# A change to a kernel

A Trainium2 kernel in raw Bass. Each change is traced through the code before it is run; then its result is given, and at the end why.

## The inputs

The reference program's inputs, by name, type and shape:

~~~text
x: float32 [64, 32, 128]
ctx_1024: float32 [64, 257, 128]
mask_Bx1xSxS2_ik1: int32 [64, 1, 32, 257]
L0_xattn_Wq: float32 [128, 128]
L0_xattn_bq: float32 [128]
L0_xattn_Wk: float32 [128, 128]
L0_xattn_bk: float32 [128]
L0_xattn_Wv: float32 [128, 128]
L0_xattn_bv: float32 [128]
L0_xattn_Wo: float32 [128, 128]
L0_xattn_bo: float32 [128]
L0_attn_Wqkv: float32 [128, 384]
L0_attn_bqkv: float32 [384]
L0_attn_W1p: float32 [128, 64]
L0_attn_W2p: float32 [128, 64]
L0_attn_plucker_scale: float32 [16]
L0_attn_Wout: float32 [128, 128]
L0_attn_bout: float32 [128]
L0_ffn_gate_w: float32 [8, 128]
L0_ffn_w13_weight: float32 [8, 512, 128]
L0_ffn_w2_weight: float32 [8, 128, 256]
L1_xattn_W_q: float32 [128, 128]
L1_xattn_b_q: float32 [128]
L1_xattn_W_k: float32 [128, 128]
L1_xattn_b_k: float32 [128]
L1_xattn_W_v: float32 [128, 128]
L1_xattn_b_v: float32 [128]
L1_xattn_W_o: float32 [128, 128]
L1_xattn_b_o: float32 [128]
L1_attn_W1: float32 [128, 384]
L1_attn_b1: float32 [384]
L1_attn_W2: float32 [128, 128]
L1_attn_b2: float32 [128]
L1_ffn_W_router: float32 [128, 8]
L1_ffn_b_router: float32 [8]
L1_ffn_W1: float32 [8, 128, 512]
L1_ffn_b1: float32 [8, 512]
L1_ffn_W2: float32 [8, 512, 128]
L1_ffn_b2: float32 [8, 128]
~~~

## The kernel

This version passes the check below. Parts that the changes do not touch are left out, as marked.

~~~python
from contextlib import ExitStack
import concourse.bass as bass
from concourse import mybir
F32 = mybir.dt.float32
I32 = mybir.dt.int32
ALU = mybir.AluOpType
ACT = mybir.ActivationFunctionType
X = mybir.AxisListType.X
B, S, SK, D = 64, 32, 257, 128
H, DH = 16, 8
GB = 4
NG = B // GB
J = 4
NGR = H // J
U = GB * NGR
KM = 256
E_N = 8
F0, F1 = 256, 512
EPS = 1e-5
BIG = 1e9
LOWEST = 3.0e38
STREAMS = 2
CONST = {}
_at = 0
for _n, _w in (("ident", 128), ("head_q", 4), ("head_qn", 4), ("quad", 4), ("fold", 32), ("causal0", 32),
               ("tril", 32), ("causal1", 32), ("order8", 128), ("order4", 32), ("tail_block", 512),
               ("jmat", 96), ("head_p", 4), ("group_p", 4), ("half", 1), ("mhalf", 1), ("eps", 1)):
    CONST[_n] = (_at, _at + _w)
    _at += _w
NCONST = _at
BCOL = {n: k for k, n in enumerate(("bq0", "bk0", "bv0", "bq1", "bk1", "bv1",
                                    "sq0", "sk0", "sv0", "sq1", "sk1", "sv1", "plucker"))}
NBCOL = len(BCOL) + 4 * E_N
BROW = {"o0": 0, "so0": 128, "o1": 256, "so1": 384, "router": 512}
NBROW = 520
def stream_steps(s):
    out = [("mask", s, 0, 0)]
    out += [("kproj", s, l, c) for l in range(2) for c in range(2)]
    out += [("vproj", s, 0, c) for c in range(4)]
    out += [("kvtail", s, 0, 0)]
    for l in range(2):
        out += [("ln", s, l, 0), ("lnT", s, l, 0), ("qproj", s, l, 0)]
        lead = 4
        for w in range(U // 2 + 3):
            if w < U // 2:
                out += [("scores", s, l, 2 * w), ("scores", s, l, 2 * w + 1)]
            if 1 <= w <= U // 2:
                out += [("ptrans", s, l, w - 1)]
            if 2 <= w <= U // 2 + 1:
                out += [("pv", s, l, w - 2)]
            if w == U // 2:
                out += [("tailT", s, l, 0)]
        out += [("tailV", s, l, 0), ("norm", s, l, 0), ("oT", s, l, 0), ("oproj", s, l, 0)]
        out += [("ln", s, l, 1), ("lnT", s, l, 1), ("qk", s, l, 0), ("vrep", s, l, 0)]
        if l == 0:
            out += [("lines", s, l, 0), ("linesT", s, l, 0), ("jlines", s, l, 0)]
        out += [("sscore", s, l, 0), ("sptrans", s, l, 0), ("spv", s, l, 0),
                ("norm", s, l, 1), ("oT", s, l, 1), ("oproj", s, l, 1)]
        out += [("ln", s, l, 2), ("lnT", s, l, 2), ("route", s, l, 0)]
        for e in range(E_N + 1):
            if e < E_N:
                out += [("up", s, l, e)]
            if e:
                out += [("down", s, l, e - 1)]
        if l == 1:
            out += [("wT", s, l, 0), ("wb2", s, l, 0)]
    out += [("store", s, 0, 0)]
    return out
FILLS = ("kproj", "vproj", "kvtail", "lnT", "qproj", "scores", "ptrans", "tailT", "oT", "oproj", "qk", "vrep",
         "lines", "linesT", "jlines", "sscore", "sptrans", "route", "up", "down", "wT", "wb2")
STEP_TIME = {"mask": 0.1, "kproj": 0.85, "vproj": 0.85, "kvtail": 0.4, "ln": 1.2, "lnT": 0.8, "qproj": 1.4,
             "scores": 0.45, "ptrans": 0.25, "pv": 0.45, "tailT": 0.6, "tailV": 0.5, "norm": 1.0, "oT": 1.0,
             "oproj": 0.8, "qk": 1.8, "vrep": 0.9, "lines": 3.0, "linesT": 1.0, "jlines": 1.0, "sscore": 4.0,
             "sptrans": 1.2, "spv": 0.9, "route": 3.0, "up": 0.9, "down": 0.3, "wT": 0.6, "wb2": 0.4, "store": 0.1}
LAG = 22.0
def build_order():
    timed = []
    for s in range(STREAMS):
        t = s * LAG
        for k, step in enumerate(stream_steps(s)):
            timed.append((t, s, k, step))
            t += STEP_TIME[step[0]]
    return [step for _, _, _, step in sorted(timed)]
WCOL = {}
_at = 0
for _n, _w in (("q0", 128), ("k0", 128), ("q1", 128), ("k1", 128), ("v01", 256), ("o0", 128), ("o1", 128),
# ... lines 87 to 90 left out
WSQ = _at
SETUP_LOADS = 5
EXPERT_LOADS = 4
def perceiver(nc, x_d, ctx_d, mask_d, wsq_d, w13_d, w2a_d, w1_d, w2b_d, const_d, bcol_d, brow_d, b2_d, out_d):
    order = build_order()
# ... lines 96 to 98 left out
    before = {}
    last = [None] * ring
    fills = [step for step in order if step[0] in FILLS]
    for n, step in enumerate(fills):
        bank_of[step] = n % ring
        before[step] = last[n % ring]
        last[n % ring] = step
    with ExitStack() as ctx:
        def sb(name, shape, dt=F32):
            return ctx.enter_context(nc.sbuf_tensor(name, shape, dt))
        def each(name, shape, dt=F32):
            return [sb(f"{name}{s}", shape, dt) for s in range(STREAMS)]
        def sem(name):
            return ctx.enter_context(nc.semaphore(name))
        def sems(name):
            return [sem(f"{name}{s}") for s in range(STREAMS)]
        bank = [ctx.enter_context(nc.psum_tensor(f"bank{k}", [128, 512], F32)) for k in range(ring)]
        attn_out = [ctx.enter_context(nc.psum_tensor(f"attn_out{s}", [128, 512], F32)) for s in range(STREAMS)]
        cst = sb("cst", [128, NCONST])
        bcol = sb("bcol", [128, NBCOL])
        brow = sb("brow", [128, NBROW])
# ... lines 120 to 126 left out
        def c(name, rows=128):
            a, b = CONST[name]
            return cst[0:rows, a:b]
        def w(name):
            a, b = WCOL[name]
            return wsq[:, a:b]
        def bc(name, rows=128):
            return bcol[0:rows, BCOL[name]:BCOL[name] + 1]
        ident = c("ident")
# ... lines 136 to 143 left out
        KT = each("KT", [128, 2, GB, SK])
        V = each("V", [128, 2 * GB, 2, 128])
# ... lines 146 to 151 left out
        xn = each("xn", [128, D])
        xnT = each("xnT", [128, D])
        qs = each("qs", [128, 256])
        BQ = each("BQ", [128, GB, J, S])
        P = each("P", [128, U, SK])
        def over_weights(s, k, rows, *shape):
            names = "a b c"[:2 * len(shape) - 1]
            sizes = dict(zip(names.split(), shape))
            return (P[s][0:rows, :, :].rearrange("p u k -> p (u k)")[:, 512 * k:512 * k + 512]
                    .rearrange(f"p ({names}) -> p {names}", **sizes))
        xnR = [over_weights(s, 0, 128, GB, NGR, S) for s in range(STREAMS)]
        KB = [over_weights(s, 1, 128, GB, NGR, S) for s in range(STREAMS)]
        VB = [over_weights(s, 2, 128, GB, NGR, 32) for s in range(STREAMS)]
        sS = [over_weights(s, 3, 128, U, S) for s in range(STREAMS)]
        sP = [over_weights(s, 4, 128, U, S) for s in range(STREAMS)]
        LQ = [over_weights(s, 5, 96, GB, J, S) for s in range(STREAMS)]
        LK = [over_weights(s, 6, 96, GB, NGR, S) for s in range(STREAMS)]
# ... lines 169 to 173 left out
        PT = each("PT", [128, 2, 512])
        tT = each("tT", [U, 128])
        On = each("On", [128, 512])
        OT = each("OT", [128, 128])
# ... lines 178 to 186 left out
        sc = each("sc", [128, E_N])
        sc2 = each("sc2", [128, E_N])
        col = each("col", [128, 4])
# ... lines 190 to 194 left out
        HT = PT
# ... lines 196 to 200 left out
        kT_done, v_done, kvtail_done, vtail_done = sems("kT_done"), sems("v_done"), sems("kvtail_done"), sems("vtail_done")
        stats_done, mean_done, eps_done, rstd_done = sems("stats_done"), sems("mean_done"), sems("eps_done"), sems("rstd_done")
        xn_done, xnT_done, xnR_done = sems("xn_done"), sems("xnT_done"), sems("xnR_done")
        q_done, qk_done, bq_done, kb_done, vb_done = sems("q_done"), sems("qk_done"), sems("bq_done"), sems("kb_done"), sems("vb_done")
        max_done, exp_done = sems("max_done"), sems("exp_done")
        pt_act, pt_vec, pv_done, tail_done = sems("pt_act"), sems("pt_vec"), sems("pv_done"), sems("tail_done")
        attn_done, rsum_done, wsel_done, on_done, oT_done = (
            sems("attn_done"), sems("rsum_done"), sems("wsel_done"), sems("on_done"), sems("oT_done"))
# ... lines 209 to 211 left out
        soft, sexp_done, spt_done = sems("softmax_step"), sems("sexp_done"), sems("spt_done")
        route_step, gate_exp, comb_done, comT_done = sems("route_step"), sems("gate_exp"), sems("comb_done"), sems("comT_done")
# ... lines 214 to 216 left out
        def at(i, l, n, k):
            return i * (2 * n) + (l * n + k)
        def wait(eng, semaphore, value):
            if not (isinstance(value, int) and value <= 0):
                eng.wait_ge(semaphore, value)
        def fill_count(step):
            n = fills.index(step)
            return n // ring + 1, (len(fills) - 1 - n % ring) // ring + 1
        def wait_full(eng, i, step):
            k, n = fill_count(step)
            eng.wait_ge(bank_full[bank_of[step]], i * n + k)
        def read(step):
            kind, s, l, m = step
            return {
                "kproj": (kT_done[s], 4, 2 * l + m + 1), "vproj": (v_done[s], 4, m + 1),
                "kvtail": (kvtail_done[s], 3, 3), "lnT": (xnT_done[s], 6, 3 * l + m + 1),
                "qproj": (q_done[s], 2, l + 1),
                "scores": (max_done[s], 2 * U, m + 1) if l == 0 else (exp_done[s], 2 * U, U + m + 1),
                "ptrans": (pt_act[s] if m % 2 else pt_vec[s], U // 2, l * U // 4 + m // 2 + 1),
                "tailT": (tail_done[s], 2, l + 1), "oT": (oT_done[s], 4, 2 * l + m + 1),
                "oproj": (x_done[s], 21, 10 * l + m + 1), "qk": (qk_done[s], 2, l + 1),
                "vrep": (vb_done[s], 2, l + 1), "lines": (p4_done[s], 1, 1), "linesT": (lT_done[s], 1, 1),
                "jlines": (lq_done[s], 2, 2), "sscore": (soft[s], 7, 1 + 3 * l),
                "sptrans": (spt_done[s], 2, l + 1), "route": (route_step[s], ROUTE_N, 1 + l * ROUTE_0),
                "up": ((h_vec[s], 12, m + 1) if l == 0 else (h_act[s], 4, m // 2 + 1) if m % 2 else
                       (h_vec[s], 12, 8 + m // 2 + 1)),
                "down": (x_done[s], 21, 10 * l + 3 + m), "wT": (comT_done[s], 1, 1), "wb2": (x_done[s], 21, 21),
            }[kind]
        def pt_ready(i, s, l, m):
            semaphore, n, k = read(("ptrans", s, l, m))
            return semaphore, i * n + k
        def wait_empty(eng, i, step):
            if before[step] is not None:
                semaphore, n, k = read(before[step])
                eng.wait_ge(semaphore, i * n + k)
            else:
                semaphore, n, k = read(last[bank_of[step]])
                wait(eng, semaphore, i * n)
        @block.sync
        def _(sp):
            for dst, src in ((cst[:, :], const_d), (bcol[:, :], bcol_d), (brow[:, :], brow_d), (wsq[:, :], wsq_d),
                             (b2[:, :], b2_d)):
                sp.dma_start(dst, src).then_inc(constants_in, 16)
            def load(i):
                for s in range(STREAMS):
                    wait(sp, xpb_done[s], i * 4)
                    sp.dma_start(xin[s][:, :], x_d[i * STREAMS + s]).then_inc(x_in[s], 16)
                    wait(sp, kvtail_done[s], i * 3)
                    wait(sp, v_done[s], i * 4)
                    wait(sp, kT_done[s], i * 4)
                    sp.dma_start(ctxT[s][:, :], ctx_d[i * STREAMS + s]).then_inc(ctx_in[s], 16)
                    wait(sp, max_done[s], i * (2 * U) - U)
                    for j in range(J):
                        sp.dma_start(maskb[s][32 * j:32 * j + 32, :, :],
                                     mask_d[i * STREAMS + s].rearrange("b q k -> q b k")).then_inc(mask_in[s], 16)
            load(0)
            for dst, src in ((w13[:, :, :], w13_d), (w2a[:, :, :, :], w2a_d), (w1[:, :, :], w1_d),
                             (w2b[:, :, :, :], w2b_d)):
                sp.dma_start(dst, src).then_inc(experts_in, 16)
            def store(i):
                for s in range(STREAMS):
                    sp.wait_ge(x_done[s], i * 21 + 21)
                    sp.dma_start(out_d[i * STREAMS + s], xs[s][:, :]).then_inc(x_out[s], 16)
            with sp.Fori(1, turns) as i:
                load(i)
                store(i - 1)
            store(turns - 1)
            for s in range(STREAMS):
                sp.wait_ge(x_out[s], turns * 16)
        @block.gpsimd
        def _(pool):
            pool.wait_ge(constants_in, 16 * SETUP_LOADS)
            nc.gpsimd.tensor_scalar(jscaled[:, :], c("jmat", 96), bc("plucker", 96), None,
                                    ALU.mult).then_inc(jscaled_done, 1)
            def taken():
                pool.sem_inc(pool_took, 1)
            def turn(i):
                for kind, s, l, m in order:
                    if kind == "mask":
                        pool.wait_ge(mask_in[s], i * 64 + 64)
                        taken()
                        nc.gpsimd.tensor_scalar(mbias[s], maskb[s][:, :, :], 0, BIG, ALU.is_equal,
                                                ALU.mult).then_inc(mask_bias[s], 1)
                    elif kind == "ln":
                        pool.wait_ge(mean_done[s], at(i, l, 3, m + 1))
                        nc.gpsimd.tensor_tensor(veps[s][:, :], mv[s][:, 1:2], c("eps"), ALU.add).then_inc(eps_done[s], 1)
                        pool.wait_ge(eps_done[s], at(i, l, 3, m + 1))
                        nc.gpsimd.tensor_tensor(rstd[s][:, :], veps[s][:, :], c("mhalf"),
                                                ALU.pow).then_inc(rstd_done[s], 1)
                        if m < 2:
                            src = xin[s] if (l, m) == (0, 0) else xs[s]
                            row = BROW[("o" if m == 0 else "so") + str(l)]
                            nc.gpsimd.tensor_tensor(xpb[s][:, :], src[:, :], brow[:, row:row + D],
                                                    ALU.add).then_inc(xpb_done[s], 1)
                    elif kind == "lnT" and m == 1:
                        pool.wait_ge(xnT_done[s], at(i, l, 3, 2))
                        taken()
                        nc.gpsimd.tensor_copy(xnR[s][:, :, :, :],
                                              xnT[s][:, :].rearrange("p (b s) -> p b s", b=GB).unsqueeze(2)
                                              .broadcast_to((128, GB, NGR, S))).then_inc(xnR_done[s], 1)
                    elif kind == "lines":
                        pool.wait_ge(p4_done[s], i + 1)
                        nc.gpsimd.tensor_tensor(pa[s][:, :], p4[s][:, 0, :], p4[s][:, 1, :],
                                                ALU.mult).then_inc(lines_step[s], 1)
                        nc.gpsimd.tensor_tensor(pb[s][:, :], p4[s][:, 2, :], p4[s][:, 3, :],
                                                ALU.mult).then_inc(lines_step[s], 1)
                        pool.wait_ge(lines_step[s], i * 6 + 2)
                        nc.gpsimd.tensor_tensor(ln6[s][:, :], pa[s][:, :], pb[s][:, :],
                                                ALU.subtract).then_inc(lines_step[s], 1)
                        pool.wait_ge(lines_step[s], i * 6 + 3)
                        nc.gpsimd.tensor_tensor(lsq[s][:, :], ln6[s][:, :], ln6[s][:, :],
                                                ALU.mult).then_inc(lines_step[s], 1)
                        pool.wait_ge(lss_done[s], i + 1)
                        nc.gpsimd.tensor_tensor(lnn[s][:, :], lss[s][:, :], c("half").broadcast_to((128, H)),
                                                ALU.pow).then_inc(lines_step[s], 1)
                        pool.wait_ge(lrn_done[s], i * 2 + 2)
                        nc.gpsimd.tensor_tensor(pa[s][:, :].rearrange("p (h c) -> p h c", c=6),
                                                ln6[s][:, :].rearrange("p (h c) -> p h c", c=6),
                                                lrn[s][:, :].unsqueeze(2).broadcast_to((128, H, 6)),
                                                ALU.mult).then_inc(lines_step[s], 1)
            turn(0)
            with pool.Fori(1, turns) as i:
                turn(i)
        @block.tensor
        def _(pe):
            pe.wait_ge(constants_in, 16 * SETUP_LOADS)
            pe.wait_ge(jscaled_done, 1)
            def turn(i):
                for step in order:
# ... lines 346 to 366 left out
                    elif kind == "lnT":
                        pe.wait_ge(xn_done[s], at(i, l, 3, m + 1))
                        nc.tensor.transpose(ps[:, 0:128], xn[s][:, :], ident).then_inc(full, 1)
                    elif kind == "qproj":
                        pe.wait_ge(xnT_done[s], at(i, l, 3, 1))
                        nc.tensor.matmul(ps[:, 0:128], w(f"q{l}"), xnT[s][:, :], start=True,
                                         stop=True).then_inc(full, 1)
                    elif kind == "scores":
                        b, g = divmod(m, NGR)
                        if m == 0:
                            pe.wait_ge(bq_done[s], at(i, l, 2, 1))
                            pe.wait_ge(kT_done[s], i * 4 + 4)
                            pe.wait_ge(kvtail_done[s], i * 3 + 3)
                        a = 32 * g
                        nc.tensor.matmul(ps[:, 0:SK], BQ[s][a:a + 32, b, :, :], KT[s][a:a + 32, l, b, :],
                                         start=True, stop=True).then_inc(full, 1)
                    elif kind == "ptrans":
                        pe.wait_ge(exp_done[s], at(i, l, U, 2 * m + 2))
# ... lines 385 to 435 left out
                    elif kind == "linesT":
                        pe.wait_ge(lines_step[s], i * 6 + 6)
                        nc.tensor.transpose(ps[0:96, 0:128], pa[s][:, :], ident).then_inc(full, 1)
                    elif kind == "jlines":
                        pe.wait_ge(lT_done[s], i + 1)
                        nc.tensor.matmul(ps[0:96, 0:128], jscaled[:, :], lT[s][:, :], start=True,
                                         stop=True).then_inc(full, 1)
                    elif kind == "sscore":
                        pe.wait_ge(bq_done[s], at(i, l, 2, 2))
                        pe.wait_ge(kb_done[s], at(i, l, 1, 1))
                        if l == 0:
                            pe.wait_ge(lq_done[s], i * 2 + 2)
# ... lines 448 to 468 left out
                    elif kind == "route":
                        pe.wait_ge(xnT_done[s], at(i, l, 3, 3))
                        nc.tensor.matmul(ps[:, 0:E_N], xnT[s][:, :], w(f"gate{l}"), start=True,
                                         stop=True).then_inc(full, 1)
                    elif kind == "up":
                        if isinstance(i, int) and m == 0:
                            pe.wait_ge(experts_in, 16 * EXPERT_LOADS)
                        wt = w13 if l == 0 else w1
                        for k in range(4):
# ... lines 478 to 482 left out
                        semaphore, n, k = read(("up", s, l, m))
# ... lines 484 to 499 left out
        def _(act):
            act.wait_ge(constants_in, 16 * SETUP_LOADS)
            def turn(i):
                for step in order:
# ... lines 504 to 506 left out
                    if kind == "kproj":
                        wait_full(act, i, step)
                        nc.scalar.activation(KT[s][:, l, 2 * m:2 * m + 2, 0:KM],
                                             ps[:, :].rearrange("p (b k) -> p b k", b=2), ACT.Identity,
                                             bias=bc(f"bk{l}")).then_inc(kT_done[s], 1)
                    elif kind == "lnT":
                        wait_full(act, i, step)
                        nc.scalar.copy(xnT[s][:, :], ps[:, 0:128]).then_inc(xnT_done[s], 1)
                    elif kind == "qproj":
                        wait_full(act, i, step)
                        nc.scalar.activation(qs[s][:, 0:128], ps[:, 0:128], ACT.Identity,
                                             bias=bc(f"bq{l}")).then_inc(q_done[s], 1)
                    elif kind == "scores":
                        act.wait_ge(max_done[s], at(i, l, U, m + 1))
                        if l == 0:
                            nc.scalar.activation(P[s][:, m, :], P[s][:, m, :], ACT.Exp, bias=nmax[s][:, m:m + 1],
# ... lines 523 to 583 left out
        def _(dve):
            dve.wait_ge(constants_in, 16 * SETUP_LOADS)
            def taken():
                dve.sem_inc(dve_took, 1)
            def ranks(i, s, start, src, n, const):
                a = src.unsqueeze(1).broadcast_to((128, n, n))
                b = src.unsqueeze(2).broadcast_to((128, n, n))
                cm = cmp8[s][:, 0:n, :, 0:n]
                nc.vector.tensor_tensor(cm[:, :, 0, :], a, b, ALU.is_ge)
                nc.vector.tensor_tensor(cm[:, :, 1, :], a, b, ALU.is_gt).then_inc(route_step[s], 1)
                dve.wait_ge(route_step[s], start + 1)
                nc.vector.tensor_tensor(cm, cm, c(const).rearrange("p (e a f) -> p e a f", e=n, a=2),
                                        ALU.mult).then_inc(route_step[s], 1)
                dve.wait_ge(route_step[s], start + 2)
                nc.vector.tensor_reduce(rank[s][:, 0:n], cm, mybir.AxisListType.XY, ALU.add).then_inc(route_step[s], 1)
                dve.wait_ge(route_step[s], start + 3)
            def turn(i):
                for step in order:
# ... lines 602 to 636 left out
                    elif kind == "lnT":
                        src = xin[s] if (l, m) == (0, 0) else xs[s]
                        dve.wait_ge(rstd_done[s], at(i, l, 3, m + 1))
                        nc.vector.tensor_scalar(xn[s][:, :], src[:, :], mv[s][:, 0:1], rstd[s][:, 0:1], ALU.subtract,
                                                ALU.mult).then_inc(xn_done[s], 1)
                    elif kind == "qproj" or kind == "qk":
                        cross = kind == "qproj"
                        dve.wait_ge(*((q_done[s], at(i, l, 1, 1)) if cross else (qk_done[s], at(i, l, 1, 1))))
                        hq = c("head_qn" if cross and l == 0 else "head_q")
                        nc.vector.tensor_tensor(
                            BQ[s][:, :, :, :],
                            qs[s][:, 0:128].rearrange("p (b s) -> p b s", b=GB).unsqueeze(2).broadcast_to((128, GB, J, S)),
                            hq.unsqueeze(1).unsqueeze(3).broadcast_to((128, GB, J, S)),
                            ALU.mult).then_inc(bq_done[s], 1)
                        if not cross:
                            nc.vector.tensor_tensor(
                                KB[s][:, :, :, :],
                                qs[s][:, 128:256].rearrange("p (b s) -> p b s", b=GB).unsqueeze(2)
                                .broadcast_to((128, GB, NGR, S)),
                                c("quad").unsqueeze(1).unsqueeze(3).broadcast_to((128, GB, NGR, S)),
                                ALU.mult).then_inc(kb_done[s], 1)
                    elif kind == "scores":
                        wait_full(dve, i, step)
                        if l == 0:
# ... lines 661 to 695 left out
                    elif kind == "oproj":
                        wait_full(dve, i, step)
                        dve.wait_ge(xpb_done[s], at(i, l, 2, m + 1))
                        if (l, m) == (0, 0):
                            wait(dve, x_out[s], i * 16)
                        nc.vector.tensor_tensor(xs[s][:, :], ps[:, 0:128], xpb[s][:, :], ALU.add).then_inc(x_done[s], 1)
                    elif kind == "vrep":
                        wait_full(dve, i, step)
                        nc.vector.tensor_tensor(VB[s][:, :, :, :], ps[:, :].rearrange("p (b g f) -> p b g f", b=GB, g=NGR),
                                                c("quad").unsqueeze(1).unsqueeze(3).broadcast_to((128, GB, NGR, 32)),
                                                ALU.mult).then_inc(vb_done[s], 1)
                    elif kind == "lines":
                        dve.wait_ge(lines_step[s], i * 6 + 4)
                        nc.vector.tensor_reduce(lss[s][:, :], lsq[s][:, :].rearrange("p (h c) -> p h c", c=6), X,
                                                ALU.add).then_inc(lss_done[s], 1)
                        dve.wait_ge(lines_step[s], i * 6 + 5)
                        nc.vector.tensor_scalar(lnn[s][:, :], lnn[s][:, :], 1e-12, None, ALU.max).then_inc(lrn_done[s], 1)
                        dve.wait_ge(lrn_done[s], i * 2 + 1)
                        nc.vector.reciprocal(lrn[s][:, :], lnn[s][:, :]).then_inc(lrn_done[s], 1)
# ... lines 715 to 751 left out
                    elif kind == "route":
                        wait_full(dve, i, step)
                        base = i * ROUTE_N + l * ROUTE_0
                        if l == 0:
                            nc.vector.tensor_reduce(col[s][:, 0:1], ps[:, 0:E_N], X, ALU.max,
                                                    negate=True).then_inc(route_step[s], 1)
                            dve.wait_ge(gate_exp[s], at(i, l, 1, 1))
                            nc.vector.tensor_reduce(col[s][:, 1:2], sc2[s][:, :], X, ALU.add).then_inc(route_step[s], 1)
                            dve.wait_ge(route_step[s], base + 2)
                            nc.vector.reciprocal(col[s][:, 2:3], col[s][:, 1:2]).then_inc(route_step[s], 1)
                            dve.wait_ge(route_step[s], base + 3)
                            nc.vector.tensor_scalar(sc[s][:, :], sc2[s][:, :], col[s][:, 2:3], None,
                                                    ALU.mult).then_inc(route_step[s], 1)
                            dve.wait_ge(route_step[s], base + 4)
                            nc.vector.tensor_reduce(gs[s][:, :], sc[s][:, :].rearrange("p (g e) -> p g e", e=2), X,
                                                    ALU.max).then_inc(route_step[s], 1)
# ... lines 768 to 772 left out
                            nc.vector.tensor_tensor(sc[s][:, :].rearrange("p (g e) -> p g e", e=2),
                                                    sc[s][:, :].rearrange("p (g e) -> p g e", e=2),
                                                    gs[s][:, :].unsqueeze(2).broadcast_to((128, 4, 2)),
                                                    ALU.mult).then_inc(route_step[s], 1)
                            dve.wait_ge(route_step[s], base + 10)
                            ranks(i, s, base + 10, sc[s][:, :], E_N, "order8")
                            nxt = base + 13
                            weights = sc[s]
                        else:
                            nc.vector.tensor_tensor(sc[s][:, :], ps[:, 0:E_N],
                                                    brow[:, BROW["router"]:BROW["router"] + E_N],
                                                    ALU.add).then_inc(route_step[s], 1)
                            dve.wait_ge(route_step[s], base + 1)
                            nc.vector.tensor_reduce(col[s][:, 0:1], sc[s][:, :], X, ALU.max,
                                                    negate=True).then_inc(route_step[s], 1)
                            ranks(i, s, base + 2, sc[s][:, :], E_N, "order8")
                            dve.wait_ge(gate_exp[s], at(i, l, 1, 1))
                            nxt = base + 5
                            weights = sc2[s]
# ... lines 792 to 837 left out
ROUTE_0, ROUTE_N = 17, 17 + 9
def constants():
    import numpy as np
    k = np.zeros((128, NCONST), np.float32)
    p = np.arange(128)
    def put(name, value):
        a, b = CONST[name]
        value = np.asarray(value, np.float32)
        k[0:value.shape[0], a:b] = value.reshape(value.shape[0], -1)
    put("ident", np.eye(128))
    own = ((p % 32)[:, None] // DH == np.arange(J)) / np.sqrt(np.float32(DH))
    put("head_q", own)
    put("head_qn", -own)
    put("quad", p[:, None] // 32 == np.arange(4))
    put("fold", p[:, None] % 32 == np.arange(32))
    tril = (np.arange(S)[None, :] <= (p % 32)[:, None]).astype(np.float32)
# ... lines 854 to 870 left out
def kernel(**inputs):
# ... lines 872 to 895 left out
    brow = np.broadcast_to(np.concatenate([a["L0_xattn_bo"], a["L0_attn_bout"], a["L1_xattn_b_o"], a["L1_attn_b2"],
                                           a["L1_ffn_b_router"]])[None, :], (128, NBROW))
# ... lines 898 to 912 left out
    aps = [nc.dram_tensor(f"{n}_in", v.shape, mybir.dt.from_np(v.dtype), kind="ExternalInput").ap() for n, v in arrays.items()]
    out = nc.dram_tensor("out", (NG, GB * S, D), F32, kind="ExternalOutput").ap()
# ... lines 915 to 918 left out
~~~

## The check

Each version is built for the chip and then run in the instruction-level simulator with its race detector on. The run must end, and the outputs must be finite and agree with the reference within bounds. A version can fail by a data race, a semaphore race, a deadlock, NaN or inf, wrong values, a read of memory that it has not written, or a refusal by the build. The simulator fills memory that was never written with NaN and refuses most reads of bytes that still belong to an earlier tile. The race detector takes semaphore waits and drains, with what follows from them, as order. Queue order serves between TensorE's matmuls and transposes, except in the row-tile case below; on another engine it does not order a compute instruction's write after an earlier compute instruction's read, whatever the distance. It also counts as data races, when nothing orders them, two engines on one PSUM bank and 32-partition quadrant, reads included; two matmuls from different row tiles of one tiling mode into one bank and quadrant; and two Pool instructions in which different Q7 cores both read or both write the same 16 partitions, the cores being counted from each operand's start partition. A wait on an engine's compute instruction covers its earlier compute instructions. Most reads of SBUF or PSUM bytes last written under another tensor's name are refused, padding included.

## Change 1, to the kernel above

~~~diff
--- before.py
+++ after.py
@@ -22,7 +22,7 @@
 STREAMS = 2
 CONST = {}
 _at = 0
-for _n, _w in (("ident", 128), ("head_q", 4), ("head_qn", 4), ("quad", 4), ("fold", 32), ("causal0", 32),
+for _n, _w in (("ident", 128), ("head_q", 4), ("head_x0", 16), ("head_x1", 16), ("quad", 4), ("fold", 32), ("causal0", 32),
                ("tril", 32), ("causal1", 32), ("order8", 128), ("order4", 32), ("tail_block", 512),
                ("jmat", 96), ("head_p", 4), ("group_p", 4), ("half", 1), ("mhalf", 1), ("eps", 1)):
     CONST[_n] = (_at, _at + _w)
@@ -33,54 +33,128 @@
 NBCOL = len(BCOL) + 4 * E_N
 BROW = {"o0": 0, "so0": 128, "o1": 256, "so1": 384, "router": 512}
 NBROW = 520
+def step_parts(kind, l, m):
+    return {
+        "mask": (("pool", 1.9), ("dve", 1.2)), "kproj": (("pe", .86), ("act", .6)), "vproj": (("pe", .86), ("dve", .65)),
+        "kvtail": (("pe", .4), ("dve", 1.7)), "ln": (("dve", .4), ("pool", 1.1)),
+        "lnT": (("dve", .3), ("pe", .11), ("act", .2 if m != 1 else .8)),
+        "qproj": (("pe", .22), ("act", .3)), "bq": (("pool", .95),), "scores": (("pe", .43), ("dve", .42), ("act", .5)),
+        "ptrans": (("pe", .43), ("act", .5) if m % 2 else ("dve", .65)), "pv": (("pe", .86),),
+        "tailT": (("pe", .11), ("act", .2)), "tailV": (("pe", .86),),
+        "norm": (("dve", .95 if m == 0 else 1.6),), "oT": (("pe", .43), ("act", .3)),
+        "oproj": (("pe", .22), ("dve", .25)), "qk": (("pe", .43), ("act", .55), ("dve", 1.3)),
+        "vrep": (("pe", .86), ("dve", .65)), "lines": (("pe", .65), ("act", .4), ("pool", 1.5)),
+        "linesN": (("dve", .2), ("pool", 3.0)), "linesU": (("dve", .3), ("pool", .35)),
+        "linesT": (("pe", .11), ("act", .2), ("dve", .65)), "jlines": (("pe", .22), ("dve", .65)),
+        "sscore": (("pe", .86 * (2 - l)), ("dve", 1.9 + .6 * l), ("act", .55)), "sptrans": (("pe", .43), ("act", .5)),
+        "spv": (("pe", .86),), "route": (("pe", .11), ("dve", .2), ("act", .1)), "pick": (("dve", 2.0 - l),),
+        "up": ((("pe", .86), ("act", .4), ("dve", .8)) if l == 0 else
+               (("pe", .86), ("act", 1.0)) if m % 2 else (("pe", .86), ("dve", 1.05))),
+        "down": (("pe", .43 * (l + 1)), ("dve", .3)), "wT": (("pe", .11), ("act", .2)),
+        "wb2": (("pe", .22), ("dve", .25)),
+    }[kind]
 def stream_steps(s):
-    out = [("mask", s, 0, 0)]
-    out += [("kproj", s, l, c) for l in range(2) for c in range(2)]
-    out += [("vproj", s, 0, c) for c in range(4)]
-    out += [("kvtail", s, 0, 0)]
+    needs = {}
+    def add(step, *after):
+        needs[(step[0], s, *step[1:])] = [(x[0], s, *x[1:]) for x in after]
+    add(("mask", 0, 0))
+    last = None
     for l in range(2):
-        out += [("ln", s, l, 0), ("lnT", s, l, 0), ("qproj", s, l, 0)]
-        lead = 4
-        for w in range(U // 2 + 3):
-            if w < U // 2:
-                out += [("scores", s, l, 2 * w), ("scores", s, l, 2 * w + 1)]
-            if 1 <= w <= U // 2:
-                out += [("ptrans", s, l, w - 1)]
-            if 2 <= w <= U // 2 + 1:
-                out += [("pv", s, l, w - 2)]
-            if w == U // 2:
-                out += [("tailT", s, l, 0)]
-        out += [("tailV", s, l, 0), ("norm", s, l, 0), ("oT", s, l, 0), ("oproj", s, l, 0)]
-        out += [("ln", s, l, 1), ("lnT", s, l, 1), ("qk", s, l, 0), ("vrep", s, l, 0)]
+        for m in range(2):
+            add(("kproj", l, m), *([last] if last else []))
+            last = ("kproj", l, m)
+    for m in range(4):
+        add(("vproj", 0, m), *([("vproj", 0, m - 1)] if m else []))
+    add(("kvtail", 0, 0))
+    for l in range(2):
+        add(("ln", l, 0), *([("down", 0, E_N - 1)] if l else []))
+        add(("lnT", l, 0), ("ln", l, 0))
+        add(("qproj", l, 0), ("lnT", l, 0))
+        for b in range(GB):
+            add(("bq", l, b), ("bq", l, b - 1) if b else ("qproj", l, 0),
+                *([("scores", l, NGR * (b - 1) - 1)] if b > 1 else []))
+        for u in range(U):
+            add(("scores", l, u), ("bq", l, u // NGR), *([("scores", l, u - 1)] if u else
+                                    [("kproj", l, 1), ("kvtail", 0, 0), ("mask", 0, 0)]))
+        for w in range(U // 2):
+            add(("ptrans", l, w), ("scores", l, 2 * w + 1), *([("ptrans", l, w - 1)] if w else []),
+                *([("pv", l, w - 2)] if w > 1 else []))
+            add(("pv", l, w), ("ptrans", l, w), *([("pv", l, w - 1)] if w else [("vproj", 0, 3)]))
+        add(("tailT", l, 0), ("scores", l, U - 1))
+        add(("tailV", l, 0), ("tailT", l, 0), ("pv", l, U // 2 - 1))
+        for m in range(2):
+            add(("norm", l, m), ("tailV", l, 0) if m == 0 else ("spv", l, 0))
+            add(("oT", l, m), ("norm", l, m))
+            add(("oproj", l, m), ("oT", l, m))
+            add(("ln", l, m + 1), ("oproj", l, m))
+            add(("lnT", l, m + 1), ("ln", l, m + 1))
+        add(("qk", l, 0), ("lnT", l, 1))
+        add(("vrep", l, 0), ("lnT", l, 1))
         if l == 0:
-            out += [("lines", s, l, 0), ("linesT", s, l, 0), ("jlines", s, l, 0)]
-        out += [("sscore", s, l, 0), ("sptrans", s, l, 0), ("spv", s, l, 0),
-                ("norm", s, l, 1), ("oT", s, l, 1), ("oproj", s, l, 1)]
-        out += [("ln", s, l, 2), ("lnT", s, l, 2), ("route", s, l, 0)]
-        for e in range(E_N + 1):
-            if e < E_N:
-                out += [("up", s, l, e)]
-            if e:
-                out += [("down", s, l, e - 1)]
-        if l == 1:
-            out += [("wT", s, l, 0), ("wb2", s, l, 0)]
-    out += [("store", s, 0, 0)]
-    return out
+            for step, before in (("lines", "lnT"), ("linesN", "lines"), ("linesU", "linesN"), ("linesT", "linesU"),
+                                 ("jlines", "linesT")):
+                add((step, 0, 0), (before, 0, 1 if before == "lnT" else 0))
+        add(("sscore", l, 0), ("qk", l, 0), *([("jlines", 0, 0)] if l == 0 else []))
+        add(("sptrans", l, 0), ("sscore", l, 0))
+        add(("spv", l, 0), ("sptrans", l, 0), ("vrep", l, 0))
+        add(("route", l, 0), ("lnT", l, 2))
+        add(("pick", l, 0), ("route", l, 0))
+        for e in range(E_N):
+            add(("up", l, e), *([("up", l, e - 1)] if e else [("lnT", l, 2)]), *([("down", l, e - 2)] if e > 1 else []))
+            add(("down", l, e), ("up", l, e), *([("down", l, e - 1)] if e else [("pick", l, 0)]))
+    add(("wT", 1, 0), ("pick", 1, 0))
+    add(("wb2", 1, 0), ("wT", 1, 0), ("down", 1, E_N - 1))
+    return needs
 FILLS = ("kproj", "vproj", "kvtail", "lnT", "qproj", "scores", "ptrans", "tailT", "oT", "oproj", "qk", "vrep",
          "lines", "linesT", "jlines", "sscore", "sptrans", "route", "up", "down", "wT", "wb2")
-STEP_TIME = {"mask": 0.1, "kproj": 0.85, "vproj": 0.85, "kvtail": 0.4, "ln": 1.2, "lnT": 0.8, "qproj": 1.4,
-             "scores": 0.45, "ptrans": 0.25, "pv": 0.45, "tailT": 0.6, "tailV": 0.5, "norm": 1.0, "oT": 1.0,
-             "oproj": 0.8, "qk": 1.8, "vrep": 0.9, "lines": 3.0, "linesT": 1.0, "jlines": 1.0, "sscore": 4.0,
-             "sptrans": 1.2, "spv": 0.9, "route": 3.0, "up": 0.9, "down": 0.3, "wT": 0.6, "wb2": 0.4, "store": 0.1}
-LAG = 22.0
+LAG = 15.0
+HOP = 0.08
 def build_order():
-    timed = []
+    needs = {}
     for s in range(STREAMS):
-        t = s * LAG
-        for k, step in enumerate(stream_steps(s)):
-            timed.append((t, s, k, step))
-            t += STEP_TIME[step[0]]
-    return [step for _, _, _, step in sorted(timed)]
+        needs |= stream_steps(s)
+    took = {x: sum(t + HOP for _, t in step_parts(x[0], x[2], x[3])) for x in needs}
+    behind = {}
+    follow = {x: [] for x in needs}
+    for x, before in needs.items():
+        for y in before:
+            follow[y].append(x)
+    def chain(x):
+        if x not in behind:
+            behind[x] = took[x] + max((chain(y) for y in follow[x]), default=0.0)
+        return behind[x]
+    free_from = {"pe": 0.0, "dve": 0.0, "act": 0.0, "pool": 0.0}
+    ends, read, order = {}, [], []
+    while len(order) < len(needs):
+        best = None
+        for x, before in needs.items():
+            if x in ends or any(y not in ends for y in before):
+                continue
+            t = max([ends[y] for y in before], default=0.0)
+            parts = step_parts(x[0], x[2], x[3])
+            start = max(t, free_from[parts[0][0]])
+            if parts[0][0] != "pe" and "pe" in dict(parts):
+                start = max(start + parts[0][1], free_from["pe"])
+            if x[0] in FILLS and len(read) >= 8 - STREAMS:
+                start = max(start, read[-(8 - STREAMS)])
+            late = max(start, free_from["pe"])
+            key = (late - free_from["pe"] > SLACK and late, -(chain(x) - LAG * x[1]), x[1], late)
+            if best is None or key < best[0]:
+                best = (key, x, t)
+        _, x, t = best
+        for engine, dur in step_parts(x[0], x[2], x[3]):
+            t = max(t, free_from[engine])
+            if engine == "pe" and x[0] in FILLS and len(read) >= 8 - STREAMS:
+                t = max(t, read[-(8 - STREAMS)])
+            t += dur
+            free_from[engine] = t
+            t += HOP
+        ends[x] = t
+        if x[0] in FILLS:
+            read.append(t)
+        order.append(x)
+    return order
+SLACK = 0.1
 WCOL = {}
 _at = 0
 for _n, _w in (("q0", 128), ("k0", 128), ("q1", 128), ("k1", 128), ("v01", 256), ("o0", 128), ("o1", 128),
@@ -152,7 +226,8 @@
         xn = each("xn", [128, D])
         xnT = each("xnT", [128, D])
         qs = each("qs", [128, 256])
-        BQ = each("BQ", [128, GB, J, S])
+        BX = each("BX", [128, 2, H, S])
+        BQ = [t[:, 0, :, :].rearrange("p (b j) s -> p b j s", b=GB) for t in BX]
         P = each("P", [128, U, SK])
         def over_weights(s, k, rows, *shape):
             names = "a b c"[:2 * len(shape) - 1]
@@ -202,6 +277,7 @@
         stats_done, mean_done, eps_done, rstd_done = sems("stats_done"), sems("mean_done"), sems("eps_done"), sems("rstd_done")
         xn_done, xnT_done, xnR_done = sems("xn_done"), sems("xnT_done"), sems("xnR_done")
         q_done, qk_done, bq_done, kb_done, vb_done = sems("q_done"), sems("qk_done"), sems("bq_done"), sems("kb_done"), sems("vb_done")
+        bx_done = sems("bx_done")
         max_done, exp_done = sems("max_done"), sems("exp_done")
         pt_act, pt_vec, pv_done, tail_done = sems("pt_act"), sems("pt_vec"), sems("pv_done"), sems("tail_done")
         attn_done, rsum_done, wsel_done, on_done, oT_done = (
@@ -229,7 +305,7 @@
             kind, s, l, m = step
             return {
                 "kproj": (kT_done[s], 4, 2 * l + m + 1), "vproj": (v_done[s], 4, m + 1),
-                "kvtail": (kvtail_done[s], 3, 3), "lnT": (xnT_done[s], 6, 3 * l + m + 1),
+                "kvtail": (kvtail_done[s], 3, 3), "lnT": (xnT_done[s], 6, 3 * l + m + 1) if m != 1 else (xnR_done[s], 2, l + 1),
                 "qproj": (q_done[s], 2, l + 1),
                 "scores": (max_done[s], 2 * U, m + 1) if l == 0 else (exp_done[s], 2 * U, U + m + 1),
                 "ptrans": (pt_act[s] if m % 2 else pt_vec[s], U // 2, l * U // 4 + m // 2 + 1),
@@ -237,7 +313,7 @@
                 "oproj": (x_done[s], 21, 10 * l + m + 1), "qk": (qk_done[s], 2, l + 1),
                 "vrep": (vb_done[s], 2, l + 1), "lines": (p4_done[s], 1, 1), "linesT": (lT_done[s], 1, 1),
                 "jlines": (lq_done[s], 2, 2), "sscore": (soft[s], 7, 1 + 3 * l),
-                "sptrans": (spt_done[s], 2, l + 1), "route": (route_step[s], ROUTE_N, 1 + l * ROUTE_0),
+                "sptrans": (spt_done[s], 2, l + 1), "route": (gate_exp[s], 2, l + 1),
                 "up": ((h_vec[s], 12, m + 1) if l == 0 else (h_act[s], 4, m // 2 + 1) if m % 2 else
                        (h_vec[s], 12, 8 + m // 2 + 1)),
                 "down": (x_done[s], 21, 10 * l + 3 + m), "wT": (comT_done[s], 1, 1), "wb2": (x_done[s], 21, 21),
@@ -251,7 +327,7 @@
                 eng.wait_ge(semaphore, i * n + k)
             else:
                 semaphore, n, k = read(last[bank_of[step]])
-                wait(eng, semaphore, i * n)
+                wait(eng, semaphore, i * n - (n - k))
         @block.sync
         def _(sp):
             for dst, src in ((cst[:, :], const_d), (bcol[:, :], bcol_d), (brow[:, :], brow_d), (wsq[:, :], wsq_d),
@@ -308,12 +384,13 @@
                             row = BROW[("o" if m == 0 else "so") + str(l)]
                             nc.gpsimd.tensor_tensor(xpb[s][:, :], src[:, :], brow[:, row:row + D],
                                                     ALU.add).then_inc(xpb_done[s], 1)
-                    elif kind == "lnT" and m == 1:
-                        pool.wait_ge(xnT_done[s], at(i, l, 3, 2))
-                        taken()
-                        nc.gpsimd.tensor_copy(xnR[s][:, :, :, :],
-                                              xnT[s][:, :].rearrange("p (b s) -> p b s", b=GB).unsqueeze(2)
-                                              .broadcast_to((128, GB, NGR, S))).then_inc(xnR_done[s], 1)
+                    elif kind == "bq":
+                        pool.wait_ge(q_done[s], at(i, l, 1, 1))
+                        if m > 1:
+                            pool.wait_ge(max_done[s], at(i, l, U, NGR * (m - 1)))
+                        nc.gpsimd.tensor_tensor(
+                            BX[s][:, m % 2, :, :], qs[s][:, 32 * m:32 * m + 32].unsqueeze(1).broadcast_to((128, H, S)),
+                            c(f"head_x{l}").unsqueeze(2).broadcast_to((128, H, S)), ALU.mult).then_inc(bx_done[s], 1)
                     elif kind == "lines":
                         pool.wait_ge(p4_done[s], i + 1)
                         nc.gpsimd.tensor_tensor(pa[s][:, :], p4[s][:, 0, :], p4[s][:, 1, :],
@@ -326,9 +403,11 @@
                         pool.wait_ge(lines_step[s], i * 6 + 3)
                         nc.gpsimd.tensor_tensor(lsq[s][:, :], ln6[s][:, :], ln6[s][:, :],
                                                 ALU.mult).then_inc(lines_step[s], 1)
+                    elif kind == "linesN":
                         pool.wait_ge(lss_done[s], i + 1)
                         nc.gpsimd.tensor_tensor(lnn[s][:, :], lss[s][:, :], c("half").broadcast_to((128, H)),
                                                 ALU.pow).then_inc(lines_step[s], 1)
+                    elif kind == "linesU":
                         pool.wait_ge(lrn_done[s], i * 2 + 2)
                         nc.gpsimd.tensor_tensor(pa[s][:, :].rearrange("p (h c) -> p h c", c=6),
                                                 ln6[s][:, :].rearrange("p (h c) -> p h c", c=6),
@@ -374,11 +453,11 @@
                     elif kind == "scores":
                         b, g = divmod(m, NGR)
                         if m == 0:
-                            pe.wait_ge(bq_done[s], at(i, l, 2, 1))
-                            pe.wait_ge(kT_done[s], i * 4 + 4)
+                            pe.wait_ge(kT_done[s], i * 4 + 2 * l + 2)
                             pe.wait_ge(kvtail_done[s], i * 3 + 3)
-                        a = 32 * g
-                        nc.tensor.matmul(ps[:, 0:SK], BQ[s][a:a + 32, b, :, :], KT[s][a:a + 32, l, b, :],
+                        if g == 0:
+                            pe.wait_ge(bx_done[s], at(i, l, GB, b + 1))
+                        nc.tensor.matmul(ps[:, 0:SK], BX[s][:, b % 2, J * g:J * g + J, :], KT[s][:, l, b, :],
                                          start=True, stop=True).then_inc(full, 1)
                     elif kind == "ptrans":
                         pe.wait_ge(exp_done[s], at(i, l, U, 2 * m + 2))
@@ -441,7 +520,7 @@
                         nc.tensor.matmul(ps[0:96, 0:128], jscaled[:, :], lT[s][:, :], start=True,
                                          stop=True).then_inc(full, 1)
                     elif kind == "sscore":
-                        pe.wait_ge(bq_done[s], at(i, l, 2, 2))
+                        pe.wait_ge(bq_done[s], at(i, l, 1, 1))
                         pe.wait_ge(kb_done[s], at(i, l, 1, 1))
                         if l == 0:
                             pe.wait_ge(lq_done[s], i * 2 + 2)
@@ -512,6 +591,9 @@
                     elif kind == "lnT":
                         wait_full(act, i, step)
                         nc.scalar.copy(xnT[s][:, :], ps[:, 0:128]).then_inc(xnT_done[s], 1)
+                        if m == 1:
+                            nc.scalar.copy(xnR[s], ps[:, 0:128].rearrange("p (b s) -> p b s", b=GB).unsqueeze(2)
+                                           .broadcast_to((128, GB, NGR, S))).then_inc(xnR_done[s], 1)
                     elif kind == "qproj":
                         wait_full(act, i, step)
                         nc.scalar.activation(qs[s][:, 0:128], ps[:, 0:128], ACT.Identity,
@@ -639,22 +721,19 @@
                         dve.wait_ge(rstd_done[s], at(i, l, 3, m + 1))
                         nc.vector.tensor_scalar(xn[s][:, :], src[:, :], mv[s][:, 0:1], rstd[s][:, 0:1], ALU.subtract,
                                                 ALU.mult).then_inc(xn_done[s], 1)
-                    elif kind == "qproj" or kind == "qk":
-                        cross = kind == "qproj"
-                        dve.wait_ge(*((q_done[s], at(i, l, 1, 1)) if cross else (qk_done[s], at(i, l, 1, 1))))
-                        hq = c("head_qn" if cross and l == 0 else "head_q")
+                    elif kind == "qk":
+                        dve.wait_ge(qk_done[s], at(i, l, 1, 1))
                         nc.vector.tensor_tensor(
-                            BQ[s][:, :, :, :],
+                            BQ[s],
                             qs[s][:, 0:128].rearrange("p (b s) -> p b s", b=GB).unsqueeze(2).broadcast_to((128, GB, J, S)),
-                            hq.unsqueeze(1).unsqueeze(3).broadcast_to((128, GB, J, S)),
+                            c("head_q").unsqueeze(1).unsqueeze(3).broadcast_to((128, GB, J, S)),
                             ALU.mult).then_inc(bq_done[s], 1)
-                        if not cross:
-                            nc.vector.tensor_tensor(
-                                KB[s][:, :, :, :],
-                                qs[s][:, 128:256].rearrange("p (b s) -> p b s", b=GB).unsqueeze(2)
-                                .broadcast_to((128, GB, NGR, S)),
-                                c("quad").unsqueeze(1).unsqueeze(3).broadcast_to((128, GB, NGR, S)),
-                                ALU.mult).then_inc(kb_done[s], 1)
+                        nc.vector.tensor_tensor(
+                            KB[s],
+                            qs[s][:, 128:256].rearrange("p (b s) -> p b s", b=GB).unsqueeze(2)
+                            .broadcast_to((128, GB, NGR, S)),
+                            c("quad").unsqueeze(1).unsqueeze(3).broadcast_to((128, GB, NGR, S)),
+                            ALU.mult).then_inc(kb_done[s], 1)
                     elif kind == "scores":
                         wait_full(dve, i, step)
                         if l == 0:
@@ -704,10 +783,11 @@
                         nc.vector.tensor_tensor(VB[s][:, :, :, :], ps[:, :].rearrange("p (b g f) -> p b g f", b=GB, g=NGR),
                                                 c("quad").unsqueeze(1).unsqueeze(3).broadcast_to((128, GB, NGR, 32)),
                                                 ALU.mult).then_inc(vb_done[s], 1)
-                    elif kind == "lines":
+                    elif kind == "linesN":
                         dve.wait_ge(lines_step[s], i * 6 + 4)
                         nc.vector.tensor_reduce(lss[s][:, :], lsq[s][:, :].rearrange("p (h c) -> p h c", c=6), X,
                                                 ALU.add).then_inc(lss_done[s], 1)
+                    elif kind == "linesU":
                         dve.wait_ge(lines_step[s], i * 6 + 5)
                         nc.vector.tensor_scalar(lnn[s][:, :], lnn[s][:, :], 1e-12, None, ALU.max).then_inc(lrn_done[s], 1)
                         dve.wait_ge(lrn_done[s], i * 2 + 1)
@@ -755,6 +835,16 @@
                         if l == 0:
                             nc.vector.tensor_reduce(col[s][:, 0:1], ps[:, 0:E_N], X, ALU.max,
                                                     negate=True).then_inc(route_step[s], 1)
+                        else:
+                            nc.vector.tensor_tensor(sc[s][:, :], ps[:, 0:E_N],
+                                                    brow[:, BROW["router"]:BROW["router"] + E_N],
+                                                    ALU.add).then_inc(route_step[s], 1)
+                            dve.wait_ge(route_step[s], base + 1)
+                            nc.vector.tensor_reduce(col[s][:, 0:1], sc[s][:, :], X, ALU.max,
+                                                    negate=True).then_inc(route_step[s], 1)
+                    elif kind == "pick":
+                        base = i * ROUTE_N + l * ROUTE_0
+                        if l == 0:
                             dve.wait_ge(gate_exp[s], at(i, l, 1, 1))
                             nc.vector.tensor_reduce(col[s][:, 1:2], sc2[s][:, :], X, ALU.add).then_inc(route_step[s], 1)
                             dve.wait_ge(route_step[s], base + 2)
@@ -779,12 +869,6 @@
                             nxt = base + 13
                             weights = sc[s]
                         else:
-                            nc.vector.tensor_tensor(sc[s][:, :], ps[:, 0:E_N],
-                                                    brow[:, BROW["router"]:BROW["router"] + E_N],
-                                                    ALU.add).then_inc(route_step[s], 1)
-                            dve.wait_ge(route_step[s], base + 1)
-                            nc.vector.tensor_reduce(col[s][:, 0:1], sc[s][:, :], X, ALU.max,
-                                                    negate=True).then_inc(route_step[s], 1)
                             ranks(i, s, base + 2, sc[s][:, :], E_N, "order8")
                             dve.wait_ge(gate_exp[s], at(i, l, 1, 1))
                             nxt = base + 5
@@ -847,7 +931,9 @@
     put("ident", np.eye(128))
     own = ((p % 32)[:, None] // DH == np.arange(J)) / np.sqrt(np.float32(DH))
     put("head_q", own)
-    put("head_qn", -own)
+    whole = (p[:, None] // DH == np.arange(H)) / np.sqrt(np.float32(DH))
+    put("head_x0", -whole)
+    put("head_x1", whole)
     put("quad", p[:, None] // 32 == np.arange(4))
     put("fold", p[:, None] % 32 == np.arange(32))
     tril = (np.arange(S)[None, :] <= (p % 32)[:, None]).astype(np.float32)
~~~

### Trace

1. The diff in order.
 - Constants: `head_qn` (4 wide) goes; `head_x0` and `head_x1` (16 each) come, `NCONST` +28.
 - `stream_steps` becomes a dependency map. `build_order` becomes a list scheduler. New kinds are `bq`, `linesN`, `linesU`, `pick`; `store` goes.
 - `BX` [128,2,16,32] replaces `BQ`, which becomes a view of slot 0. `bx_done` is new.
 - `read` changes for `lnT` m=1 (`xnR_done`) and `route` (`gate_exp`); `wait_empty` uses `i * n - (n - k)`.
 - Pool: the `xnR` copy and its `taken()` go; `bq` is added; lines is split.
 - PE: `scores` uses K=128, with changed `kT_done` and `bx_done` waits; `sscore` changes its `bq_done` count.
 - ACT: writes `xnR` from PSUM.
 - DVE: the `qproj` branch goes, lines is split, and route is split into route and pick.

2. Constants. Old head j of quadrant g had K rows 32g..32g+31 and mask `(p%32)//8 == j`. New head h=4g+j has mask `p//8 == h` over all 128 rows. Both select rows 8h..8h+7; the other rows contribute zero times a `KT` value. Is `KT` written on every partition? ACT writes `KT[s][:, l, 2m:2m+2, 0:KM]` on all 128, and kvtail supplies column 256 under the `kvtail_done` wait. The sign is negative for l=0, as `head_qn` was.

3. Scheduler. Can an engine wait on something later in the list? The four compute engines walk one `order`, and a step is appended only after its listed needs. `before` refers to an earlier fill; its reader sits in that fill's own step. For bq m=2, Pool waits `max_done` for NGR*1=4, scores 3, and the map requires scores 3. For m=3 it is 8, scores 7, likewise required. Scores 4b follows bq b. No cycle appears. Every step named as a need is defined, and `SLACK` is assigned before the call inside `perceiver`.

4. Could kvtail or vproj come before kproj(0,0), where the context wait might stand (that PE code is left out)? Kproj(0,0) costs 1.62 and leads through kproj(0,1) to scores 0, 3.24 in front of it; kvtail has 2.26. Vproj has 6.68 but joins only at pv 0, which is far behind scores 0 on the chain. All three start as soon as PE is free, so kproj(0,0) goes first in each stream.

5. Slot reuse of `BX`.
 - bq 0 writes slot 0, bq 1 slot 1, bq 2 slot 0 after `max_done` 4. DVE's max of scores 3 waited for the bank, so PE has finished reading batch 0.
 - At l=1, slots 0 and 1 are written after `q_done` 2. ACT had `wait_full` on qproj, and that PE instruction covers all earlier scores and sscore.
 - Turn i=4, l=1, b=3: the wait is 4*8+4+4=40 and increments arrive in that order. At i=7 the last is 64.
 - DVE's qk writes slot 0 through `BQ` after `qk_done`, which stands behind PE's scores, each group behind `bx_done`. PE then waits `bq_done` i*2+l+1, matching one increment per layer.

6. Who reads `qs` when ACT overwrites it in qk? Pool's four bq reads. PE waited for `bx_done` b+1=4 before scores 12, so the later qk fill carries that order to ACT. In the other direction, PE's sscore waited for `bq_done` and `kb_done`, so qproj of l=1 follows DVE's reads.

7. `xnR` lies over the first 512 words of `P`. Could ACT write it while P is still read? Its `wait_full` on lnT(l,1) follows norm, oT, oproj and ln, and PE's transposes are earlier on PE. Readers of the old xnR are PE instructions too. ACT may read PSUM with a repeated pattern, and the output is fp32 in SBUF. The bank is released by `xnR_done` i*2+l+1; ACT's xnT copy stands before it and is covered.

8. `wait_empty` across turns: the previous turn's count is (i-1)*n+k, exactly `i*n-(n-k)`. At i=0 it is at most 0 and skipped. In the loop i≥1, so it is at least k.

9. kT wait: l=0 needs i*4+2, l=1 needs i*4+4; kproj is chained in that order, so 2 means both halves of layer 0. ctxT is reloaded only after all counts i*4, i*3, i*4, and those do not need the new load.

10. Lines. Counts 1..4 in lines, 5 in linesN, 6 in linesU. DVE waits for 4, then increments `lss_done`; Pool waits for that; DVE waits for 5, does two steps, then Pool waits for `lrn_done` 2. Each wait points backwards.

11. Route and pick. For l=0, route gives route_step +1, pick starts from `gate_exp` and gives +2, +3. For l=1, route gives +1 and +2, then `ranks(base+2)` gives +3..+5, `nxt = base+5`. DVE already waited for base+1 before reading sc. The `gate_exp` release counts one per layer, matching DVE's own wait; ACT's instruction is left out. up may now precede pick; whether `cmp8` shares bytes with an up buffer is not printed.

12. x_done: oproj 1, 2, down 3..10, then 11, 12, 13..20, wb2 21; the map chains these. up e follows down e-2, so a write of the `HT` slot after `wait_full` follows PE's read.

13. Removed `taken()`: `pool_took` has no printed waiter; the rest is not shown. A hidden wait with the old count would hang, but no printed line has one.

14. The new matmul has K=128, M=128, N=257, one bank. PE needed row tiles before and no longer does. Pool's bq operands all start at partition 0, so cores keep their own 16 partitions. SBUF grows by 2 KiB per stream plus 112 bytes; the total cannot be formed.

15. The riskiest new access is Pool's rewrite of a `BX` slot while PE may be reading it; `pool.wait_ge(max_done[s], at(i, l, U, NGR * (m - 1)))` closes it. What remains are hidden uses, a `pool_took` waiter, a buffer shared by up and pick, or space. A pass is forecast.

Verdict before the run: it passes the check (chance of passing: 77 in 100).

### Result

The version failed with a data race.

~~~text
RaceCondition: Single-core race (core 0)
WRITE(xnT0) without proper synchronization with prior op READ(xnT0) which is PE instruction #266, but this WRITE is only synchronized with PE instructions through #258.
Prior Instruction I-915 :  PE Matmult out=[dt.float32@bank5_set+384:[[512, 128], [1, 128]]] in=[dt.float32@xnT0_set:[[128, 128], [1, 128]], dt.float32@w13_set+384:[[4096, 128], [1, 128]]] start_tensor_calc=True stop_tensor_calc=True tile_size=(128, 128) tile_position=(0, 0)  update:S[bank_full5]++1
Current Instruction I-3232 : ACT TensorCopy wait:S[bank_full3]>=16 out=[dt.float32@xnT0_set:[[128, 128], [1, 128]]] in=[dt.float32@bank3_set:[[512, 128], [1, 128]]]  update:S[xnT_done0]++1
~~~

## Trying a fix

The message says that ACT's copy into `xnT0`, released by `bank_full3` at 16, is ordered only behind PE through #258, while PE #266 has already read `xnT0`. Offset 384 of `w13` makes #266 the last matmul of `up` for expert 0, layer 0, stream 0. The copy must be `lnT` with m=2, since the next `lnT` follows `down` 7. The printed `up` never waits for `xnT_done`; it relied on `route` standing earlier on PE. The line `add(("up", l, e), ...)` needs only `lnT`, and the longer up chain puts `up` before `route`. List order does not hold PE for ACT. A repair must give `up` m=0 `route`'s count, 3 per layer; later experts follow it. Forcing `route` first would undo the new schedule. No other printed PE branch shows this slip.

~~~diff
--- before.py
+++ after.py
@@ -553,4 +553,6 @@
                         if isinstance(i, int) and m == 0:
                             pe.wait_ge(experts_in, 16 * EXPERT_LOADS)
+                        if m == 0:
+                            pe.wait_ge(xnT_done[s], at(i, l, 3, 3))
                         wt = w13 if l == 0 else w1
                         for k in range(4):
~~~

The wait holds expert 0 until ACT's third copy of the layer, in both layers and streams, and queue order holds the other experts. ACT's copy stands earlier in the same order, so no cycle arises; `at(i, l, 3, 3)` is the count that `route` already uses, and no space is added. A second fault could still show where left-out code relied on `route` or ranking before `up`, such as a shared scratch buffer. A pass is likelier than not. Chance of passing: 77 in 100.

The patched version passed the check.

The run confirms the cause, and the wait cures it: expert 0 now waits for the copy that it reads, and PE's order carries the later experts. It showed no second fault; the patched version was not run on a chip. Some lines of the `up` branch are left out; that they hold no wait for this copy follows from the message. The sentence "Forcing `route` first would undo the new schedule" is false: one added need on `up` 0 would put `route` and its `xnT_done` wait ahead on PE and leave the scheduler standing (not run). So "A repair must give `up` m=0 `route`'s count" is too strict as well.

## Why change 1 failed

The deciding rule is that a step's place in the shared list is no order between engines; a semaphore wait is needed. The Trainium skill's architecture overview says that engines run in parallel unless a semaphore stands between them. Before the change, the `xnT_done` wait in "route", ahead on PE's queue, covered the "up" matmuls. After it, `up` 0 stands ahead of that wait, so a chip is exposed too and could multiply stale `xnT` (not run).

The trace in hindsight. Step 11 stopped short. It rightly wrote "up may now precede pick" and then asked only whether `cmp8` shared bytes with an up buffer. It never asked whether up may also precede route, or which wait "up" had inherited from route's place in the old order. Step 12 checked the `x_done` counts and the `HT` slot that up's result goes to, but not up's input `xnT`.

Adding up the `step_parts` times would have shown the order. For l=0, up 0 and up 1 put 2 × 2.30 = 4.60 ahead of up 2, against 0.65 + 2.08 + 0.89 = 3.62 through route, pick and down 0. For l=1 it is 2.07 + 2.02 = 4.09 against 0.65 + 1.08 + 1.32 = 3.05. So up comes first in both layers.

Step 3 tested the order only for cycles. A need in the map orders issue and adds no semaphore wait. Step 15 therefore named the wrong riskiest access, the `BX` slot, which its own wait does close.

To carry over. When a change reorders steps, check for every step that each read or overwrite of a buffer that another engine also uses is covered by a wait: in its own branch, ahead of it on the same engine's queue in the new order, or through a chain of such waits. A wait inherited from a neighbour that now comes later no longer counts.
